# A change to a kernel

A Trainium2 kernel in Tile. Each change is traced through the code before it is run; then its result is given, and at the end why.

## The inputs

The reference program's inputs, by name, type and shape:

~~~text
x: float32 [2, 2048, 512]
cond_1024: float32 [2, 512]
L0_cond_Wm: float32 [512, 3072]
L0_cond_bm: float32 [3072]
L0_cond_Lam_re: float32 [128]
L0_cond_Lam_im: float32 [128]
L0_cond_B_re: float32 [128, 512]
L0_cond_B_im: float32 [128, 512]
L0_cond_C_re: float32 [512, 128]
L0_cond_C_im: float32 [512, 128]
L0_cond_D_diag: float32 [512]
L0_cond_log_step: float32 [128]
L0_cond_Wc: float32 [512, 1024]
L0_cond_bc: float32 [1024]
L0_cond_W1: float32 [512, 2048]
L0_cond_b1: float32 [2048]
L0_cond_W2: float32 [2048, 512]
L0_cond_b2: float32 [512]
L1_cond_ln_g: float32 [512]
L1_cond_ln_b: float32 [512]
L1_cond_Wg: float32 [512, 512]
L1_cond_bg: float32 [512]
L1_cond_Wb: float32 [512, 512]
L1_cond_bb: float32 [512]
L1_cond_Wqkv: float32 [1536, 512]
L1_cond_bqkv: float32 [1536]
L1_cond_Wp: float32 [512, 512]
L1_cond_bp: float32 [512]
L1_cond_W1: float32 [2048, 512]
L1_cond_b1: float32 [2048]
L1_cond_W2: float32 [512, 2048]
L1_cond_b2: float32 [512]
~~~

## The kernel

This version passes the check below. Parts that the changes do not touch are left out, as marked.

~~~python
from contextlib import ExitStack
import concourse.bass as bass
import concourse.tile as tile
from concourse import mybir
from concourse.masks import make_identity
from concourse._compat import with_exitstack
F32 = mybir.dt.float32
HALF = mybir.dt.float32r
I32 = mybir.dt.int32
AF = mybir.ActivationFunctionType
ALU = mybir.AluOpType
AX = mybir.AxisListType
PSUM = bass.MemoryType.PSUM
DRAM = bass.MemoryType.DRAM
P = 128
EPS = 1e-5
ROUND = 12582912.0
LOG2E = 1.4426950408889634
LN2_HI = 0.693359375
LN2_LO = -2.12194440e-4
TWO_OVER_PI = 0.6366197723675814
PIO2_1 = 1.5703125
PIO2_2 = 4.837512969970703125e-4
PIO2_3 = 7.54978995489188216e-8
N_MOD = 10
SHIFT_A, SCALE_A, GATE_A, SHIFT_F, SCALE_F, GATE_F, SCALE_C, SHIFT_C, GAMMA, BETA = range(N_MOD)
V_D, V_B1, V_B2, V_LNG, V_LNB, V_BQ, V_BK, V_BV, V_BP = 40, 44, 60, 64, 68, 72, 76, 80, 84
V_LRE, V_LIM, V_STEP = 88, 89, 90
N_VECS = 91
# ... lines 30 to 51 left out
):
    nc = tc.nc
    NB, L, D = x.shape
    KC = D // P
    CH = 512
    TT = CH // P
    NCH = L // CH
    FC = w1.shape[1] // P
    NH, HD = 16, 32
    NG = D // P
    NKT = L // P
    NQ = L // CH
    const = ctx.enter_context(tc.tile_pool(name="const", bufs=1))
    small = ctx.enter_context(tc.tile_pool(name="small", bufs=2))
    dpool = ctx.enter_context(tc.tile_pool(name="dpool", bufs=1, space=DRAM))
    vec = const.tile([P, N_VECS], F32, name="vec")
    nc.sync.dma_start(vec, vecs)
    cond = const.tile([P, KC, NB], F32, name="cond")
    nc.sync.dma_start(cond, condT.rearrange("(k p) b -> p k b", p=P))
    ident = const.tile([P, P], F32, name="ident")
    make_identity(nc, ident)
    cond_q = const.tile([P, KC, 32], F32, name="cond_q")
    nc.gpsimd.memset(cond_q, 0.0)
    nc.gpsimd.tensor_copy(cond_q[:, :, :NB], cond)
    four = const.tile([P, NB], F32, name="four")
    mod = const.tile([P, N_MOD, KC, NB], F32, name="mod")
    u_scale = const.tile([P, KC, NB], F32, name="u_scale")
    z_scale = const.tile([P, KC, NB], F32, name="z_scale")
    z_shift = const.tile([P, KC, NB], F32, name="z_shift")
    gate_b2 = const.tile([P, KC, NB], F32, name="gate_b2")
    r_scale = const.tile([P, KC, NB], F32, name="r_scale")
    r_shift = const.tile([P, KC, NB], F32, name="r_shift")
    s_scale = const.tile([P, KC, NB], F32, name="s_scale")
    s_shift = const.tile([P, KC, NB], F32, name="s_shift")
    x2 = [dpool.tile([L, D], F32, name=f"x2_{b}") for b in range(NB)]
    kd = [dpool.tile([2, D, L], F32, name=f"kd_{b}") for b in range(NB)]
    qd = [dpool.tile([2, D, L], F32, name=f"qd_{b}") for b in range(NB)]
    vd = [dpool.tile([L, D], F32, name=f"vd_{b}") for b in range(NB)]
    od = [dpool.tile([D, L], F32, name=f"od_{b}") for b in range(NB)]
    sd = [dpool.tile([NH, L], F32, name=f"sd_{b}") for b in range(NB)]
    invd = [dpool.tile([NH, L], F32, name=f"invd_{b}") for b in range(NB)]
    def per_feature(at):
        return vec[:, at : at + KC].unsqueeze(2).to_broadcast([P, KC, NB])
    def rsqrt(v, y, n):
        nc.vector.tensor_scalar(
            y.bitcast(I32), v.bitcast(I32), -0.5, float(0x5F3759DF), ALU.mult, ALU.add
        )
        for _ in range(3):
            a = small.tile([P, n], F32, name="rs_a", tag=f"rs_a{n}")
            nc.vector.tensor_mul(a, y, y)
            b = small.tile([P, n], F32, name="rs_b", tag=f"rs_b{n}")
            nc.vector.tensor_mul(b, a, v)
            c = small.tile([P, n], F32, name="rs_c", tag=f"rs_c{n}")
            nc.vector.tensor_scalar(c, b, -0.5, 1.5, ALU.mult, ALU.add)
            nc.vector.tensor_mul(y, y, c)
    def ln_stats(src, n, mean, rstd):
        mv = small.tile([P, n, 2], F32, name="ln_mv", tag=f"ln_mv{n}")
        for t in range(n):
            st = small.tile([P, 6], F32, name="ln_st", tag="ln_st", bufs=4)
            nc.vector.bn_stats(st, src[:, t, :])
            nc.vector.bn_aggr(mv[:, t, :], st)
        v = small.tile([P, n], F32, name="ln_v", tag=f"ln_v{n}")
        nc.vector.tensor_scalar(v, mv[:, :, 1], EPS, None, ALU.add)
        nc.vector.tensor_copy(mean, mv[:, :, 0])
        rsqrt(v, rstd, n)
    def normalise(dst, src, mean, rstd, t):
        nc.vector.tensor_scalar(
            dst, src, mean[:, t : t + 1], rstd[:, t : t + 1], ALU.subtract, ALU.mult
        )
    def to_features(dst, xn, scale, shift, b, k, psum, tag):
        pt = psum.tile([P, CH], F32, name="pt_tf", tag=tag)
        for t in range(TT):
            nc.tensor.transpose(pt[:, t * P : (t + 1) * P], xn[:, t, k * P : (k + 1) * P], ident)
        nc.scalar.activation(
            dst[:, k, :], pt, AF.Identity,
            bias=shift[:, k, b : b + 1], scale=scale[:, k, b : b + 1],
        )
    def halves(hi, lo, psum, bias):
        nc.scalar.activation(hi, psum, AF.Identity, bias=bias, scale=1.0)
        nc.vector.scalar_tensor_tensor(lo, psum, bias, hi.bitcast(F32), ALU.add, ALU.subtract)
    def along_rows(dst, cols, psum, tag):
        pt = psum.tile([P, CH], F32, name="pt_ar", tag=tag)
        for k in range(KC):
            nc.tensor.matmul(
                pt[:, k * P : (k + 1) * P], cols[k].to_broadcast([P, P]), ident,
                start=True, stop=True,
            )
        nc.scalar.copy(dst, pt)
    ctx.enter_context(tc.manual_schedule())
    early, late = ExitStack(), ExitStack()
    xnp = late.enter_context(tc.tile_pool(name="xnp", bufs=1))
    xlate = late.enter_context(tc.tile_pool(name="xlate", bufs=1))
    wlate = late.enter_context(tc.tile_pool(name="wlate", bufs=1))
    work1 = late.enter_context(tc.tile_pool(name="work", bufs=2))
    banks = [late.enter_context(tc.tile_pool(name="ps_a", bufs=1, space=PSUM))]
    banks.append(early.enter_context(tc.tile_pool(name="ps_b", bufs=1, space=PSUM)))
    ps1 = early.enter_context(tc.tile_pool(name="ps", bufs=2, space=PSUM, side="right"))
    xpool = early.enter_context(tc.tile_pool(name="xpool", bufs=1, side="right"))
    wts = early.enter_context(tc.tile_pool(name="wts", bufs=1, side="right"))
    s5c = early.enter_context(tc.tile_pool(name="s5c", bufs=1, side="right"))
    gates = early.enter_context(tc.tile_pool(name="gates", bufs=1, side="right"))
    feat = early.enter_context(tc.tile_pool(name="feat", bufs=1, side="right"))
    s5w = early.enter_context(tc.tile_pool(name="s5w", bufs=1, side="right"))
    class Banks:
        def tile(self, shape, dtype, name, tag=None):
            banks.append(banks.pop(0))
            return banks[-1].tile(shape, dtype, name=name, tag="ps")
    ones = Banks()
    order = [(b, c) for b in range(NB) for c in range(NCH)]
    index = {bc: i for i, bc in enumerate(order)}
    xt, xns, fts = {}, {}, {}
    def load_x(b, c):
        i = index[b, c] % 3
        xt[b, c] = (xlate if i == 1 else xpool).tile([P, TT, D], F32, name=f"x_{b}_{c}", tag=f"x{i}")
        nc.sync.dma_start(
            xt[b, c], x[b, c * CH : (c + 1) * CH, :].rearrange("(t p) d -> p t d", p=P)
        )
    sources = [(w_mod, 512 * i) for i in range(6)] + [(w_c, 0), (w_c, 512), (w_gT, 0), (w_bT, 0)]
    wms = {}
    def load_mod(m, pool, tag):
        src, at = sources[m]
        wms[m] = pool.tile([P, KC, D], F32, name=f"wm{m}", tag=tag)
        nc.sync.dma_start(wms[m], src[:, at : at + D].rearrange("(k p) f -> p k f", p=P))
    def modulate(pm, *ms, first=0):
        for i, m in enumerate(ms, first):
            w = wms.pop(m)
            pq = ps1.tile([P, D], F32, name="pq", tag="ph")
# ... lines 179 to 182 left out
            quarters = work1.tile([P, D], F32, name="quarters", tag="hid", bufs=3)
# ... lines 184 to 187 left out
    def modulated(pm, *ms):
        for i, m in enumerate(ms):
            at = slice(i * KC * NB, (i + 1) * KC * NB)
            nc.vector.tensor_tensor(
                mod[:, m], pm[:, at].rearrange("p (k b) -> p k b", b=NB), per_feature(4 * m), ALU.add
            )
# ... lines 194 to 196 left out
    br = s5w.tile([P, D], F32, name="br", tag="m2")
    bi = s5w.tile([P, D], F32, name="bi", tag="m3")
    c2_re = s5c.tile([P, D], F32, name="c2_re")
    c2_im = s5c.tile([P, D], F32, name="c2_im")
# ... lines 201 to 208 left out
    w1_sb = wts.tile([P, KC, FC * P], F32, name="w1_sb")
    w2_sb = wts.tile([P, FC, D], F32, name="w2_sb")
# ... lines 211 to 215 left out
    def col(name):
        return s5c.tile([P, 1], F32, name=name)
    def ts(dst, a, s1, s2, op0, op1=None):
        if op1 is None:
            nc.vector.tensor_scalar(dst, a, s1, None, op0)
        else:
            nc.vector.tensor_scalar(dst, a, s1, s2, op0, op1)
    def stt(dst, a, s, b, op0, op1):
        nc.vector.scalar_tensor_tensor(dst, a, s, b, op0, op1)
    def poly(dst, r, cs):
        ts(dst, r, cs[-1], None, ALU.mult)
        for c in reversed(cs[1:-1]):
            stt(dst, dst, c, r, ALU.add, ALU.mult)
        ts(dst, dst, cs[0], None, ALU.add)
    def exp_full(dst, a, n):
        q, k, r = col(f"{n}q"), col(f"{n}k"), col(f"{n}r")
        ts(q, a, 88.0, -87.0, ALU.min, ALU.max)
        ts(k, q, LOG2E, ROUND, ALU.mult, ALU.add)
        ts(k, k, ROUND, None, ALU.subtract)
        stt(r, k, -LN2_HI, q, ALU.mult, ALU.add)
        stt(r, k, -LN2_LO, r, ALU.mult, ALU.add)
        poly(dst, r, [1.0, 1.0, 1 / 2, 1 / 6, 1 / 24, 1 / 120, 1 / 720, 1 / 5040])
        e = s5c.tile([P, 1], I32, name=f"{n}e")
        ts(e, k, 127.0, 8388608.0, ALU.add, ALU.mult)
        nc.vector.tensor_mul(dst, dst, e.bitcast(F32))
# ... lines 241 to 258 left out
    half, odd, turn, sign, even = col("half"), col("odd"), col("turn"), col("sign"), col("even")
    ts(half, qk, 0.5, -0.25, ALU.mult, ALU.add)
    ts(half, half, ROUND, ROUND, ALU.add, ALU.subtract)
    stt(odd, half, -2.0, qk, ALU.mult, ALU.add)
    ts(turn, half, 0.5, -0.25, ALU.mult, ALU.add)
    ts(turn, turn, ROUND, ROUND, ALU.add, ALU.subtract)
    stt(sign, turn, -2.0, half, ALU.mult, ALU.add)
    ts(sign, sign, -2.0, 1.0, ALU.mult, ALU.add)
    ts(even, odd, -1.0, 1.0, ALU.mult, ALU.add)
    t_re = s5c.tile([P, CH], F32, name="t_re")
    t_im = s5c.tile([P, CH], F32, name="t_im")
# ... lines 270 to 278 left out
    def phases():
        n = 1
        ta = s5w.tile([P, CH], F32, name="ta", tag="m0")
        tb = s5w.tile([P, CH], F32, name="tb", tag="m1")
        while n < CH:
            neg = s5c.tile([P, 1], F32, name="neg")
# ... lines 285 to 306 left out
    bT_re = s5c.tile([P, KC, P], F32, name="bT_re")
    bT_im = s5c.tile([P, KC, P], F32, name="bT_im")
    bb_re = s5w.tile([P, D], F32, name="bb_re", tag="m4")
    bb_im = s5w.tile([P, D], F32, name="bb_im", tag="m5")
# ... lines 311 to 313 left out
    stt(bb_im, bi, k_re, bb_im, ALU.mult, ALU.add)
    nc.gpsimd.tensor_scalar(c2_re, c2_re, 2.0, None, ALU.mult)
    nc.gpsimd.tensor_scalar(c2_im, c2_im, -2.0, None, ALU.mult)
    gate, last, bus, hs, pos, hids = {}, {}, {}, {}, {}, {}
    def gate_row(b, name, cols):
        g = gates.tile([P, D], F32, name=f"{name}_{b}", tag=name)
        along_rows(g, [cols[:, k, b : b + 1] for k in range(KC)], ones, None)
        gate[b, name] = g
    def normalised(b, c):
        xc = xt[b, c]
        mean = small.tile([P, TT], F32, name="mean")
        rstd = small.tile([P, TT], F32, name="rstd")
        ln_stats(xc, TT, mean, rstd)
        xn = xnp.tile([P, TT, D], F32, name="xn")
        for t in range(TT):
            normalise(xn[:, t, :], xc[:, t, :], mean, rstd, t)
        xns[b, c] = xn
    def features(b, c, k, scale, shift, tag):
        if k == 0:
            fts[b, c] = (wlate if tag == "hT" else feat).tile([P, KC, CH], F32, name="fT", tag=tag)
        to_features(fts[b, c], xns[b, c], scale, shift, b, k, ones, None)
    def tag_of(b, c):
        return f"f{index[b, c] % 2}"
    def s5_features(b, c, k):
        features(b, c, k, u_scale, mod[:, SHIFT_A], tag_of(b, c))
    def s5_in(b, c):
        uT = fts.pop((b, c))
        bu = []
        for w in (bT_re, bT_im):
            pu = ones.tile([P, CH], F32, name="pu")
            for k in range(KC):
                nc.tensor.matmul(pu, w[:, k, :], uT[:, k, :], start=k == 0, stop=k == KC - 1)
            bu.append(pu)
        bus[b, c] = bu
    def s5_turn(b, c):
        bu = bus.pop((b, c))
        m = [s5w.tile([P, CH], F32, name=f"m{i}") for i in range(6)]
        nc.vector.tensor_mul(m[0], bu[0], t_re)
        nc.vector.tensor_mul(m[3], bu[0], t_im)
        nc.vector.tensor_mul(m[1], bu[1], t_im)
        nc.vector.tensor_mul(m[2], bu[1], t_re)
        nc.vector.tensor_add(m[0], m[0], m[1])
        nc.gpsimd.tensor_tensor(m[2], m[2], m[3], ALU.subtract)
        bus[b, c] = m
    def s5_scan(b, c):
        m = bus.pop((b, c))
        d = decay.to_broadcast([P, CH])
        for src, dst, i in ((0, 1, 0), (2, 3, 1)):
            first = 0.0 if c == 0 else last[b, i]
            nc.vector.tensor_tensor_scan(m[dst], d, m[src], first, ALU.mult, ALU.add)
        h_re, h_im = m[0], m[4]
        nc.vector.tensor_mul(m[0], m[1], t_re)
        nc.gpsimd.tensor_mul(m[4], m[1], t_im)
        nc.vector.tensor_mul(m[2], m[3], t_im)
        nc.gpsimd.tensor_mul(m[5], m[3], t_re)
        nc.vector.tensor_sub(h_re, m[0], m[2])
        nc.gpsimd.tensor_tensor(h_im, m[4], m[5], ALU.add)
        for i, h in enumerate((h_re, h_im)):
            keep = small.tile([P, 1], F32, name=f"last{i}")
            nc.vector.tensor_copy(keep, h[:, CH - 1 : CH])
            last[b, i] = keep
        hs[b, c] = h_re, h_im
    def s5_direct(b, c, tiles=range(TT)):
        xc, xn = xt[b, c], xns[b, c]
        for t in tiles:
            nc.gpsimd.tensor_tensor(xn[:, t, :], xn[:, t, :], gate[b, "r_scale"], ALU.mult)
            nc.gpsimd.tensor_tensor(xc[:, t, :], xc[:, t, :], gate[b, "r_shift"], ALU.add)
            nc.gpsimd.tensor_tensor(xc[:, t, :], xc[:, t, :], xn[:, t, :], ALU.add)
    def s5_out(b, c, t):
        xc = xt[b, c]
        h_re, h_im = hs[b, c]
        cols = slice(t * P, (t + 1) * P)
        pa = ones.tile([P, CH], F32, name="pa")
        nc.tensor.matmul(pa, h_re[:, cols], c2_re, start=True, stop=False)
        nc.tensor.matmul(pa, h_im[:, cols], c2_im, start=False, stop=True)
        g = work1.tile([P, D], F32, name="gated")
        nc.vector.tensor_mul(g, pa, gate[b, "gate_a"])
        nc.gpsimd.tensor_tensor(xc[:, t, :], xc[:, t, :], g, ALU.add)
    def ff_norm(b, c):
        normalised(b, c)
        for t in range(TT):
            nc.gpsimd.tensor_tensor(xt[b, c][:, t, :], xt[b, c][:, t, :], gate[b, "gb2"], ALU.add)
    def ff_features(b, c, k):
        features(b, c, k, z_scale, z_shift, tag_of(b, c))
    def ff_first(b, c, f):
        ph = ps1.tile([P, CH], F32, name="ph")
        for k in range(KC):
            nc.tensor.matmul(
                ph, w1_sb[:, k, f * P : (f + 1) * P], fts[b, c][:, k, :], start=k == 0, stop=k == KC - 1
            )
        hids[f] = work1.tile([P, CH], F32, name="hid", bufs=3)
        nc.scalar.activation(
            hids[f], ph, AF.Gelu_apprx_tanh, bias=vec[:, V_B1 + f : V_B1 + f + 1], scale=1.0
        )
    def ff_second(b, c, f):
        if f == 0:
            pos[b, c] = ps1.tile([P, TT, D], F32, name="po", bufs=1)
        hid = hids.pop(f)
        for t in range(TT):
            nc.tensor.matmul(
                pos[b, c][:, t, :], hid[:, t * P : (t + 1) * P], w2_sb[:, f, :],
                start=f == 0, stop=f == FC - 1,
            )
    def ff_out(b, c):
        xc, po = xt[b, c], pos.pop((b, c))
        for t in range(TT):
            g = work1.tile([P, D], F32, name="gated")
            nc.vector.tensor_mul(g, po[:, t, :], gate[b, "gate_f"])
            nc.gpsimd.tensor_tensor(xc[:, t, :], xc[:, t, :], g, ALU.add)
    def at_norm(b, c):
        normalised(b, c)
        xc = xt.pop((b, c))
        for t in range(TT):
            nc.gpsimd.tensor_tensor(xc[:, t, :], xc[:, t, :], bp_row, ALU.add)
        nc.sync.dma_start(x2[b][c * CH : (c + 1) * CH, :].rearrange("(t p) d -> p t d", p=P), xc)
    def at_features(b, c, k):
        features(b, c, k, s_scale, s_shift, "hT")
    def at_heads(b, c, i):
        w, bias, dst = ((wk, V_BK, kd[b]), (wq, V_BQ, qd[b]))[i // KC]
        g, hT = i % KC, fts[b, c]
        at = slice(c * CH, (c + 1) * CH)
        pk = ones.tile([P, CH], F32, name="pk")
        for k in range(KC):
            nc.tensor.matmul(
                pk, w[:, k, g * P : (g + 1) * P], hT[:, k, :], start=k == 0, stop=k == KC - 1
            )
        hi = work1.tile([P, CH], HALF, name="hi")
        lo = work1.tile([P, CH], HALF, name="lo", bufs=1)
        halves(hi, lo, pk, vec[:, bias + g : bias + g + 1])
        nc.sync.dma_start(dst[0, g * P : (g + 1) * P, at], hi.bitcast(F32))
        nc.sync.dma_start(dst[1, g * P : (g + 1) * P, at], lo.bitcast(F32))
    def at_values(b, c, t):
        pv = ones.tile([P, CH], F32, name="pv")
        for k in range(KC):
            nc.tensor.matmul(
                pv, fts[b, c][:, k, t * P : (t + 1) * P], wv[:, k, :], start=k == 0, stop=k == KC - 1
            )
        vt = work1.tile([P, D], F32, name="vt", tag="gated")
        nc.vector.tensor_add(vt, pv, bv_row)
        nc.sync.dma_start(vd[b][c * CH + t * P : c * CH + (t + 1) * P, :], vt)
    def s5_gates(b):
        gate_row(b, "r_scale", r_scale)
        gate_row(b, "r_shift", r_shift)
        gate_row(b, "gate_a", mod[:, GATE_A])
    start = order[0]
    spare = ps1.tile([P, TT, D], F32, name="spare", tag="po", bufs=1)
    modulate(spare[:, 0], SHIFT_A, SCALE_A)
    for dst, src in ((bT_re, bb_re), (bT_im, bb_im)):
        pb = ones.tile([P, CH], F32, name="pb")
        for k in range(KC):
            nc.tensor.transpose(pb[:, k * P : (k + 1) * P], src[:, k * P : (k + 1) * P], ident)
        nc.scalar.copy(dst.rearrange("p k q -> p (k q)"), pb)
    modulate(spare[:, 1], GATE_A)
    normalised(*start)
# ... lines 468 to 487 left out
    tmp = small.tile([P, KC, NB], F32, name="zs")
# ... lines 489 to 501 left out
    load_mod(9, wlate, "hT")
    load_x(*order[1])
    wkqv = []
    for name, src in (("wk", w_kT), ("wq", w_qT), ("wv", w_vT)):
        w = wlate.tile([P, KC, D], F32, name=name)
        nc.sync.dma_start(w, src.rearrange("(k p) f -> p k f", p=P))
        wkqv.append(w)
    wk, wq, wv = wkqv
    bv_row = wlate.tile([P, D], F32, name="bv_row")
    bp_row = wlate.tile([P, D], F32, name="bp_row")
    def rest_of_mod():
        pm = ones.tile([P, 2 * KC * NB], F32, name="pm")
        modulate(pm, GAMMA, BETA)
        modulated(pm, GAMMA, BETA)
        nc.vector.tensor_mul(s_scale, mod[:, GAMMA], per_feature(V_LNG))
        nc.vector.tensor_mul(s_shift, mod[:, GAMMA], per_feature(V_LNB))
        nc.vector.tensor_add(s_shift, s_shift, mod[:, BETA])
    def rows_of_biases():
        along_rows(bv_row, [vec[:, V_BV + k : V_BV + k + 1] for k in range(KC)], ones, None)
        along_rows(bp_row, [vec[:, V_BP + k : V_BP + k + 1] for k in range(KC)], ones, None)
    for i, now in enumerate(order):
        due = {(f, h): [] for f in range(FC + 1) for h in range(2)}
        ahead = order[i + 1] if i + 1 < len(order) else None
        behind = order[i - 1] if i else None
        def quarters_from(f, what, chunk):
            for k in range(KC):
                due[f + k // 2, k % 2].append((what, *chunk, k))
        if i == 0:
            due[1, 1].append((rest_of_mod,))
            due[2, 1].append((rows_of_biases,))
        if behind:
            due[0, 1].append((at_norm, *behind))
            quarters_from(2, at_features, behind)
            for j in range(2 * KC):
                due[4 + j, 1].append((at_heads, *behind, j))
            for t in range(TT):
                if ahead:
                    due[12 + t, 1].append((at_values, *behind, t))
        if ahead:
            if ahead[1] == 0:
                due[3, 0].append((s5_gates, ahead[0]))
                due[3, 1].append((gate_row, ahead[0], "gb2", gate_b2))
            due[3, 1].append((normalised, *ahead))
            quarters_from(5, s5_features, ahead)
            due[7, 1].append((s5_in, *ahead))
            due[7, 1].append((s5_turn, *ahead))
            due[8, 1].append((s5_scan, *ahead))
            due[8, 1].append((s5_direct, *ahead))
            quarters_from(10, s5_out, ahead)
            due[12, 0].append((ff_norm, *ahead))
            quarters_from(14, ff_features, ahead)
        if i + 2 < len(order):
            due[3, 1].append((load_x, *order[i + 2]))
        def run_due(at):
            for what, *args in due[at]:
                what(*args)
        for f in range(FC):
            ff_first(*now, f)
            run_due((f, 0))
            if f:
                ff_second(*now, f - 1)
            run_due((f, 1))
        ff_second(*now, FC - 1)
        ff_out(*now)
        if ahead and ahead[0] != now[0]:
            gate_row(ahead[0], "gate_f", mod[:, GATE_F])
    early.close()
    banks.pop(1 if banks[0].name == "ps_a" else 0)
    left = []
    for chunk in order[-2:]:
        for t in range(TT):
            left.append((at_values, *chunk, t))
    for j in range(2 * KC):
        left.insert(TT + j, (at_heads, *order[-1], j))
    for k in range(KC):
        left.insert(TT + k, (at_features, *order[-1], k))
    NX = 10
    NY = NKT - NX
    YW = NY * P // 2
    kpools = [ctx.enter_context(tc.tile_pool(name="kpool0", bufs=2, side="right"))]
    qpool = ctx.enter_context(tc.tile_pool(name="qpool", bufs=4, side="right"))
    ring = ctx.enter_context(tc.tile_pool(name="ring", bufs=21, side="right"))
    rows_r = ctx.enter_context(tc.tile_pool(name="rows_r", bufs=2, side="right"))
    ps = ctx.enter_context(tc.tile_pool(name="ps2", bufs=1, space=PSUM, side="right"))
    dsum = ctx.enter_context(tc.tile_pool(name="dsum", bufs=3, space=DRAM))
    ISQ = 1.0 / float(D) ** 0.5
    NPAIR = NH // 2
# ... lines 589 to 593 left out
    for n, (b, p, _) in enumerate(blocks):
        if (b, p) not in pairs:
            pairs.append((b, p))
            opens.append(n)
    pair_of = [pairs.index((b, p)) for b, p, _ in blocks]
    kst, qst, shifts, runs, tops = {}, {}, {}, {}, {}
    kept, probs, outs, ends = {}, {}, {}, {}
    def load_k(i):
        b, p = pairs[i]
        for e in range(2):
            f = slice(HD * (2 * p + e), HD * (2 * p + e + 1))
            ks = kpools[i % 2].tile([P, L], HALF, name="ks")
            for r in range(4):
                nc.sync.dma_start(ks[32 * r : 32 * r + 32, :].bitcast(F32), kd[b][r % 2, f, :])
            kst[i, e] = ks
    def load_q(n):
        b, p, c = blocks[n]
        qs = qpool.tile([P, 2, CH], HALF, name="qs")
        for e in range(2):
            f = slice(HD * (2 * p + e), HD * (2 * p + e + 1))
            for i in range(4):
                at = slice(32 * i, 32 * i + 32)
                nc.sync.dma_start(qs[at, e, :].bitcast(F32), qd[b][i // 2, f, c * CH : (c + 1) * CH])
        qst[n] = qs
    def load_v(i):
        b, p = pairs[i]
        for e in range(2):
            f = slice(HD * (2 * p + e), HD * (2 * p + e + 1))
            nc.sync.dma_start(vst[i % 2][:, :, 2 * e, :], vd[b][:, f].rearrange("(t p) d -> p t d", p=P))
    def raw_scores(n, kt):
        s = ps.tile([P, 2, CH], F32, name="s", bufs=2)
        for e in range(2):
            nc.tensor.matmul(
                s[:, e, :], kst[pair_of[n], e][:, kt * P : (kt + 1) * P], qst[n][:, e, :],
                start=True, stop=True,
            )
        return s
    def keep(n, kt):
        s = raw_scores(n, kt)
        x = ring.tile([P, 2, CH], F32, name="x")
        nc.scalar.copy(x, s)
        kept[n, kt] = x
        if kt == 1:
            runs[n] = rows_r.tile([P, 2, CH], F32, name="run")
        if kt > 0:
            nc.vector.tensor_tensor(runs[n], s, kept[n, 0] if kt == 1 else runs[n], ALU.max)
    def across(n, e, t):
        if (e, t) == (0, 0):
            tops[n] = small.tile([P, 2 * TT, 2], F32, name="top", bufs=3)
        m = ps.tile([P, 2, CH], F32, name="m")
        for i in range(2):
            k = NX * P + i * YW
            nc.tensor.matmul(
                m[:, i, :YW], qst[n][:, e, t * P : (t + 1) * P], kst[pair_of[n], e][:, k : k + YW],
                start=True, stop=True,
            )
        j = e * TT + t
        nc.vector.tensor_reduce(tops[n][:, j, 0:1], m[:, :, :YW], AX.XY, ALU.max, negate=True)
    def turn_run(n, e):
        pt = ps.tile([P, TT, P], F32, name="pt_run", tag="pt")
        for t in range(TT):
            nc.tensor.transpose(pt[:, t, :], runs[n][:, e, t * P : (t + 1) * P], ident)
        nc.vector.tensor_reduce(tops[n][:, e * TT : (e + 1) * TT, 1], pt, AX.X, ALU.max, negate=True)
        if e == 1:
            neg = small.tile([P, 2 * TT], F32, name="neg", bufs=3)
            nc.vector.tensor_reduce(neg, tops[n], AX.X, ALU.min)
            tops[n] = neg
            runs.pop(n)
    def spread(n):
        pt = ps.tile([P, CH], F32, name="pt_neg", tag="pt")
        nc.tensor.transpose(pt[: 2 * TT, :P], tops.pop(n), ident)
        row = small.tile([2 * TT, P], F32, name="neg_row")
        nc.scalar.copy(row, pt[: 2 * TT, :P])
        flat = dsum.tile([1, 2 * CH], F32, name="flat")
        nc.sync.dma_start(flat.rearrange("o (t p) -> (o t) p", p=P), row)
        shift = rows.tile([P, 2, CH], F32, name="shift")
        nc.sync.dma_start(shift.rearrange("p e q -> p (e q)"), flat.to_broadcast([P, 2 * CH]))
        shifts[n] = shift
    def take_off(n, kt):
        x = kept[n, kt]
        nc.gpsimd.tensor_tensor(x, x, shifts[n], ALU.add)
    def make(n, kt):
        s = raw_scores(n, kt)
        x = ppool.tile([P, 2, CH], F32, name="pT")
        nc.vector.tensor_tensor(x, s, shifts[n], ALU.add)
        kept[n, kt] = x
    def exponentials(n, kt):
        x = kept.pop((n, kt))
        nc.scalar.activation(x, x, AF.Exp)
        probs[n, kt] = x
    def weighted(n, kt, first, final):
        if first:
            outs[n] = ps_o.tile([P, CH], F32, name="o")
        x = probs.pop((n, kt))
        v = vst[pair_of[n] % 2]
        for e in range(2):
# ... lines 690 to 693 left out
        if final:
            b, p, c = blocks[n]
            raw = work.tile([P, CH], F32, name="raw")
            nc.scalar.copy(raw, outs.pop(n))
            cols = slice(c * CH, (c + 1) * CH)
            for e in range(2):
                j = 2 * p + e
                nc.sync.dma_start(sd[b][j : j + 1, cols], raw[32 + 32 * e : 33 + 32 * e, :])
            for e in range(2):
                j = 2 * p + e
                if n == len(blocks) - 1:
                    dst = ends["o"][1][64 + HD * e : 64 + HD * e + HD, 1, :]
                else:
                    dst = od[b][HD * j : HD * j + HD, cols]
                nc.sync.dma_start(dst, raw[96 * e : 96 * e + 32, :])
    held, ending = {}, {}
    def last_rows(b):
        g_row = rows.tile([P, D], F32, name="g_row", bufs=1)
        along_rows(g_row, [s_scale[:, k, b : b + 1] for k in range(KC)], ps, "pt")
        t_row = rows.tile([P, D], F32, name="t_row", bufs=1)
        along_rows(t_row, [s_shift[:, k, b : b + 1] for k in range(KC)], ps, "pt")
        ending[b] = g_row, t_row
    def fetch_sums(b, c, heads=slice(0, NH), width=64):
        src = sd[b][heads, c * CH : (c + 1) * CH].rearrange("h (s i) -> h s i", i=width)
        sm = small.tile([P, 64], F32, name="sm")
        rows_used = src.shape[0] * src.shape[1]
        nc.sync.dma_start(sm[:rows_used, :width], src)
        held[b, c, "sm"] = sm[:rows_used, :width]
    def invert(b, c, heads=slice(0, NH), width=64):
        sm = held.pop((b, c, "sm"))
        nc.vector.reciprocal(sm, sm)
        nc.sync.dma_start(invd[b][heads, c * CH : (c + 1) * CH].rearrange("h (s i) -> h s i", i=width), sm)
    def fetch(b, qt):
        at = slice(qt * P, (qt + 1) * P)
        o4 = work.tile([P, NG, P], F32, name="o4")
        nc.sync.dma_start(o4, od[b][:, at].rearrange("(g r) q -> r g q", r=P))
        by = work.tile([P, NG, P], F32, name="by")
        heads = invd[b][:, at].rearrange("(g j) q -> j g q", j=4)
        for j in range(4):
            nc.sync.dma_start(
                by[32 * j : 32 * j + 32, :, :], heads[j : j + 1, :, :].to_broadcast([32, NG, P])
            )
        xr = work.tile([P, D], F32, name="xr", bufs=3)
        nc.sync.dma_start(xr, x2[b][at, :])
        held[b, qt] = o4, by, xr
    def divide(b, qt):
        o4, by, xr = held[b, qt]
        nc.gpsimd.tensor_tensor(o4, o4, by, ALU.mult)
        held[b, qt] = o4, xr
    def project(b, qt, groups=tuple(range(NG))):
        o4, h, *py = held[b, qt]
        if py:
            py = py[0]
        elif len(groups) == NG:
            py = ps.tile([P, 2, CH], F32, name="py2", tag="m")[:, 0, :]
        else:
            py = ps.tile([P, CH], F32, name="py", tag="pt")
        for g in groups:
            nc.tensor.matmul(py, o4[:, g, :], wp[:, g, :], start=g == 0, stop=g == NG - 1)
        held[b, qt] = o4, h, py
        if groups[-1] == NG - 1:
            held[b, qt] = h, moments(h, py)
    def moments(h, py):
        nc.vector.tensor_add(h, py, h)
        st = small.tile([P, 6], F32, name="st3")
        nc.vector.bn_stats(st, h)
        mv = small.tile([P, 2], F32, name="mv3", bufs=4)
        nc.vector.bn_aggr(mv, st)
        return mv
    def deviation(b, qt):
        h, mv = held[b, qt]
        w = ps.tile([P, 3], F32, name="dev", tag="pt")
        v, c = w[:, 0:1], w[:, 1:2]
        half = small.tile([P, 1], F32, name="half3")
        y = small.tile([P, 1], F32, name="scale3", bufs=3)
        nc.vector.tensor_scalar(v, mv[:, 1:2], EPS, None, ALU.add)
        nc.vector.tensor_scalar(half, v, -0.5, None, ALU.mult)
        nc.vector.tensor_scalar(
            y.bitcast(I32), v.bitcast(I32), -0.5, float(0x5F3759DF), ALU.mult, ALU.add
        )
        for _ in range(3):
            nc.vector.tensor_scalar(c, y, y, half, ALU.mult, ALU.mult)
            nc.vector.scalar_tensor_tensor(y, c, 1.5, y, ALU.add, ALU.mult)
        shift = small.tile([P, 1], F32, name="shift3", bufs=3)
        nc.vector.tensor_scalar(c, mv[:, 0:1], y, None, ALU.mult)
        nc.vector.tensor_scalar(shift, c, -1.0, None, ALU.mult)
        held[b, qt] = h, y, shift
    def last_norm(b, qt):
        h, scale, shift = held[b, qt]
        z = ps.tile([P, CH], F32, name="z", tag="pt")
        nc.scalar.activation(z, h, AF.Identity, bias=shift, scale=scale)
        y = work.tile([P, D], F32, name="y")
        nc.vector.tensor_tensor(y, z, ending[b][0], ALU.mult)
        held[b, qt] = h, y
    def close(b, qt):
        h, y = held.pop((b, qt))
        nc.gpsimd.tensor_tensor(h, h, ending[b][1], ALU.add)
        nc.gpsimd.tensor_tensor(y, y, h, ALU.add)
        nc.sync.dma_start(out[b, qt * P : (qt + 1) * P, :], y)
    LB, LC = NB - 1, NQ - 1
    def spare(name):
        return ring.tile([P, 2, CH], F32, name=name, tag="x")
    def end_fetch():
        cols = slice(LC * CH, (LC + 1) * CH)
        ends["o"] = [spare("o01"), spare("o23")]
        ends["by"] = [spare("by01"), spare("by23")]
        ends["h"] = [spare("h01"), spare("h23")]
        for g in range(NG - 1):
            nc.sync.dma_start(ends["o"][g // 2][:, g % 2, :], od[LB][g * P : g * P + P, cols])
            end_divisors(range(4 * g, 4 * g + 4))
        for t in range(TT):
            at = slice((LC * TT + t) * P, (LC * TT + t + 1) * P)
            nc.sync.dma_start(ends["h"][t // 2][:, t % 2, :], x2[LB][at, :])
    def end_fetch_more():
        cols = slice(LC * CH, (LC + 1) * CH)
        nc.sync.dma_start(ends["o"][1][: P // 2, 1, :], od[LB][D - P : D - P // 2, cols])
    def end_divisors(heads):
        cols = slice(LC * CH, (LC + 1) * CH)
        for j in heads:
            at = slice(HD * (j % 4), HD * (j % 4) + HD)
            nc.sync.dma_start(
                ends["by"][j // 8][at, j // 4 % 2, :], invd[LB][j : j + 1, cols].to_broadcast([HD, CH])
            )
    def end_divide(g):
        o, by = ends["o"][g // 2][:, g % 2, :], ends["by"][g // 2][:, g % 2, :]
        nc.gpsimd.tensor_tensor(o, o, by, ALU.mult)
    def end_project(groups):
        if "py" not in ends:
            ends["py"] = [ps.tile([P, 2, CH], F32, name="py4", tag="s", bufs=2) for _ in range(2)]
        for t in range(TT):
            for g in groups:
                nc.tensor.matmul(
                    ends["py"][t // 2][:, t % 2, :], ends["o"][g // 2][:, g % 2, t * P : (t + 1) * P],
                    wp[:, g, :], start=g == 0, stop=g == NG - 1,
                )
    def end_last():
        late = slice(NH - 4, NH)
        fetch_sums(LB, LC, late, 32)
        invert(LB, LC, late, 32)
        end_divisors(range(NH - 4, NH))
        o, by = ends["o"][1][:, 1, :], ends["by"][1][:, 1, :]
        nc.vector.tensor_tensor(o, o, by, ALU.mult)
        end_project([NG - 1])
        g_row, t_row = ending[LB]
        mv = small.tile([P, TT, 2], F32, name="mv4")
        for t in range(TT):
            h, py = ends["h"][t // 2][:, t % 2, :], ends["py"][t // 2][:, t % 2, :]
            nc.vector.tensor_add(h, py, h)
            st = small.tile([P, 6], F32, name="st3")
            nc.vector.bn_stats(st, h)
            nc.vector.bn_aggr(mv[:, t, :], st)
        v = small.tile([P, TT], F32, name="v4")
        scale = small.tile([P, TT], F32, name="scale4")
        shift = small.tile([P, TT], F32, name="shift4")
        nc.vector.tensor_scalar(v, mv[:, :, 1], EPS, None, ALU.add)
        rsqrt(v, scale, TT)
        nc.vector.scalar_tensor_tensor(shift, mv[:, :, 0], -1.0, scale, ALU.mult, ALU.mult)
        for t in range(TT):
            qt = LC * TT + t
            h = ends["h"][t // 2][:, t % 2, :]
            y = ends["o"][t // 2][:, t % 2, :]
            nc.scalar.activation(y, h, AF.Identity, bias=shift[:, t : t + 1], scale=scale[:, t : t + 1])
            nc.gpsimd.tensor_tensor(h, h, t_row, ALU.add)
            nc.vector.tensor_tensor(y, y, g_row, ALU.mult)
            nc.vector.tensor_tensor(y, y, h, ALU.add)
            nc.sync.dma_start(out[LB, qt * P : (qt + 1) * P, :], y)
    AHEAD = 15
    NP = 8
    twice = (3, 7)
    keeps, m = [], 0
    for i in range(NP):
        w = 2 if i in twice else 1
        keeps.append(list(range(m, m + w)))
        m += w
    uses, kx, ky = [], 0, NX
    for i in range(NP):
        if (i + AHEAD) % NP in twice:
            uses.append([kx, kx + 1])
            kx += 2
        else:
            uses.append([kx, ky])
            kx += 1
            ky += 1
    assert m == NX and kx == NX and ky == NKT
    due = {}
    def after(j, what, *args):
        due.setdefault(j, []).append((what, args))
    N = len(blocks)
    FIRST = -AHEAD - 8
    OPEN = -4
    for i, n in enumerate(opens):
        free = NP * (max(m for m in range(N) if pair_of[m] == i - 2) + 1) if i > 1 else FIRST
        after(max(free, NP * n - AHEAD - 12), load_k, i)
        after(max(OPEN, NP * n - 9), load_v, i)
    for n in range(N):
        after(max(FIRST + 1 + n, NP * n - AHEAD - 6), load_q, n)
        after(NP * n - AHEAD + NP + 1, turn_run, n, 0)
        after(NP * n - AHEAD + NP + 3, turn_run, n, 1)
        after(NP * n - AHEAD + NP + 4, spread, n)
    for b in range(NB):
        for c in range(NQ):
            j = NP * (blocks.index((b, NPAIR - 1, c)) + 1) + 1
            if (b, c) == (LB, LC):
                most = slice(0, NH - 4)
                j = NP * (N - 1) - 2
                after(j - 3, fetch_sums, b, c, most)
                after(j - 1, invert, b, c, most)
                after(j + 1, end_fetch)
                after(NP * (N - 1) + 3, end_fetch_more)
                for g in range(NG - 1):
                    after(j + 5 + g, end_divide, g)
                after(NP * N + 2, end_project, list(range(NG - 1)))
                after(NP * N + 20, end_last)
                continue
            after(j, fetch_sums, b, c)
            after(j + 2, invert, b, c)
            if c == 0:
                after(j + 2, last_rows, b) if b == LB else after(NP * (NPAIR * NQ * (b + 1) + 2), last_rows, b)
            for t in range(TT):
                qt = c * TT + t
                if b == LB:
                    k = j + 3 + 2 * t
                    after(k + 3, project, b, qt)
                else:
                    k = NP * (NPAIR * NQ * (b + 1) + 2 + 3 * qt // 2) + 3
                    for g in range(NG):
                        after(k + 3 + g, project, b, qt, (g,))
                last = k + 3 if b == LB else k + 6
                after(k, fetch, b, qt)
                after(k + 2, divide, b, qt)
                after(last + 1, deviation, b, qt)
                after(last + 2, last_norm, b, qt)
                after(last + 3, close, b, qt)
    def run_due(j):
        for what, args in due.pop(j, ()):
            what(*args)
    def block_at(j):
        n, i = divmod(j, NP)
        return (n, i) if 0 <= n < N else (None, i)
    for j in range(FIRST, NP * N + 2):
        if j == OPEN:
            assert not left
            late.close()
            fixed = ctx.enter_context(tc.tile_pool(name="fixed", bufs=1))
            kpools.append(ctx.enter_context(tc.tile_pool(name="kpool1", bufs=2)))
            ppool = ctx.enter_context(tc.tile_pool(name="ppool", bufs=2))
            rows = ctx.enter_context(tc.tile_pool(name="rows", bufs=2))
            work = ctx.enter_context(tc.tile_pool(name="work2", bufs=2))
            ps_o = ctx.enter_context(tc.tile_pool(name="ps_o", bufs=1, space=PSUM))
            vst = [fixed.tile([P, NKT, 3, HD], F32, name=f"v{i}") for i in range(2)]
            for v in vst:
                nc.gpsimd.memset(v[:, :, 1, :], 1.0)
            wp = fixed.tile([P, KC, D], F32, name="wp")
        if j == 2:
            nc.sync.dma_start(wp, w_pT.rearrange("(k p) f -> p k f", p=P))
        if j == NP:
            nc.gpsimd.tensor_scalar(wp, wp, ISQ, None, ALU.mult)
        run_due(j)
        n, i = block_at(j + AHEAD)
        todo = list(keeps[i]) if n is not None else []
        now, k = block_at(j)
        if now is not None and uses[k][1] >= NX:
# ... lines 956 to 960 left out
        for kt in todo:
            keep(n, kt)
        if j == -AHEAD - 1:
            at_norm(*order[-1])
            pieces = TT
        elif -AHEAD <= j < -AHEAD + 2:
            pieces = 2
        elif j >= -AHEAD + 2:
            pieces = -(-len(left) // (OPEN - j)) if j < OPEN else 0
        else:
            pieces = 0
        for _ in range(pieces):
            what, *args = left.pop(0)
            what(*args)
        if now is not None:
            exponentials(now, uses[k][1])
        n, i = block_at(j + 1)
        if n is not None:
            for kt in uses[i]:
                if kt < NX:
                    take_off(n, kt)
        n, i = block_at(j - 1)
        if n is not None:
            for h, kt in enumerate(uses[i]):
                weighted(n, kt, i == 0 and h == 0, i == NP - 1 and h == 1)
    for j in sorted(due):
        run_due(j)
def kernel(**inputs):
    import numpy as np
# ... lines 990 to 993 left out
    def cols(v):
        return v.reshape(-1, P).T
    wqkv = a[o + "Wqkv"].reshape(16, 32, 3, 512)
    bqkv = a[o + "bqkv"].reshape(16, 32, 3)
# ... lines 998 to 1024 left out
    feeds = {f"in_{k}": np.ascontiguousarray(v) for k, v in feeds.items()}
    nc = bacc.Bacc("TRN2", target_bir_lowering=False, num_devices=1)
    args = [
        nc.dram_tensor(k, v.shape, mybir.dt.from_np(v.dtype), kind="ExternalInput").ap()
        for k, v in feeds.items()
    ]
    args.append(nc.dram_tensor("out_0", a["x"].shape, F32, kind="ExternalOutput").ap())
    with tile.TileContext(nc) as tc:
        tile_s5_block_then_sln_attention(tc, *args)
    return run_bass_kernel_spmd(nc, [feeds], core_ids=[0]).results[0]["out_0"]
~~~

## The check

Each version is built for the chip and then run in the instruction-level simulator with its race detector on. The run must end, and the outputs must be finite and agree with the reference within bounds. A version can fail by a data race, a semaphore race, a deadlock, NaN or inf, wrong values, a read of memory that it has not written, or a refusal by the build. The simulator fills memory that was never written with NaN and refuses most reads of bytes that still belong to an earlier tile. Tile gives a tile its slot at its first write; tiles of one tag take their slots in the order in which the code first writes them, while other ready work may be reordered; a deadlock over slots is found when the kernel is built.

## Change 1, to the kernel above

~~~diff
--- before.py
+++ after.py
@@ -442,14 +442,18 @@
         halves(hi, lo, pk, vec[:, bias + g : bias + g + 1])
         nc.sync.dma_start(dst[0, g * P : (g + 1) * P, at], hi.bitcast(F32))
         nc.sync.dma_start(dst[1, g * P : (g + 1) * P, at], lo.bitcast(F32))
-    def at_values(b, c, t):
+    def at_values(b, c, t, beside_norm=False):
         pv = ones.tile([P, CH], F32, name="pv")
         for k in range(KC):
             nc.tensor.matmul(
                 pv, fts[b, c][:, k, t * P : (t + 1) * P], wv[:, k, :], start=k == 0, stop=k == KC - 1
             )
         vt = work1.tile([P, D], F32, name="vt", tag="gated")
-        nc.vector.tensor_add(vt, pv, bv_row)
+        if beside_norm:
+            nc.scalar.copy(vt, pv)
+            nc.gpsimd.tensor_tensor(vt, vt, bv_row, ALU.add)
+        else:
+            nc.vector.tensor_add(vt, pv, bv_row)
         nc.sync.dma_start(vd[b][c * CH + t * P : c * CH + (t + 1) * P, :], vt)
     def s5_gates(b):
         gate_row(b, "r_scale", r_scale)
@@ -570,7 +574,7 @@
     left = []
     for chunk in order[-2:]:
         for t in range(TT):
-            left.append((at_values, *chunk, t))
+            left.append((at_values, *chunk, t, chunk != order[-1]))
     for j in range(2 * KC):
         left.insert(TT + j, (at_heads, *order[-1], j))
     for k in range(KC):
@@ -751,44 +755,47 @@
         for g in groups:
             nc.tensor.matmul(py, o4[:, g, :], wp[:, g, :], start=g == 0, stop=g == NG - 1)
         held[b, qt] = o4, h, py
-        if groups[-1] == NG - 1:
-            held[b, qt] = h, moments(h, py)
-    def moments(h, py):
+    def moments(b, qt):
+        o4, h, py = held[b, qt]
         nc.vector.tensor_add(h, py, h)
         st = small.tile([P, 6], F32, name="st3")
         nc.vector.bn_stats(st, h)
         mv = small.tile([P, 2], F32, name="mv3", bufs=4)
         nc.vector.bn_aggr(mv, st)
-        return mv
-    def deviation(b, qt):
-        h, mv = held[b, qt]
-        w = ps.tile([P, 3], F32, name="dev", tag="pt")
-        v, c = w[:, 0:1], w[:, 1:2]
-        half = small.tile([P, 1], F32, name="half3")
-        y = small.tile([P, 1], F32, name="scale3", bufs=3)
-        nc.vector.tensor_scalar(v, mv[:, 1:2], EPS, None, ALU.add)
-        nc.vector.tensor_scalar(half, v, -0.5, None, ALU.mult)
-        nc.vector.tensor_scalar(
-            y.bitcast(I32), v.bitcast(I32), -0.5, float(0x5F3759DF), ALU.mult, ALU.add
-        )
-        for _ in range(3):
+        ht = o4.rearrange("p g q -> p (g q)")
+        nc.gpsimd.tensor_tensor(ht, h, ending[b][1], ALU.add)
+        held[b, qt] = h, ht, mv
+    def deviation(b, qt, part):
+        h, ht, mv, *w = held[b, qt]
+        if part == 0:
+            dev = ps.tile([P, 3], F32, name="dev", tag="pt")
+            half = small.tile([P, 1], F32, name="half3")
+            y = small.tile([P, 1], F32, name="scale3", bufs=3)
+            v = dev[:, 0:1]
+            nc.vector.tensor_scalar(v, mv[:, 1:2], EPS, None, ALU.add)
+            nc.vector.tensor_scalar(half, v, -0.5, None, ALU.mult)
+            nc.vector.tensor_scalar(
+                y.bitcast(I32), v.bitcast(I32), -0.5, float(0x5F3759DF), ALU.mult, ALU.add
+            )
+        else:
+            dev, half, y = w
+        c = dev[:, 1:2]
+        for _ in range(1 + part):
             nc.vector.tensor_scalar(c, y, y, half, ALU.mult, ALU.mult)
             nc.vector.scalar_tensor_tensor(y, c, 1.5, y, ALU.add, ALU.mult)
-        shift = small.tile([P, 1], F32, name="shift3", bufs=3)
-        nc.vector.tensor_scalar(c, mv[:, 0:1], y, None, ALU.mult)
-        nc.vector.tensor_scalar(shift, c, -1.0, None, ALU.mult)
-        held[b, qt] = h, y, shift
+        if part == 0:
+            held[b, qt] = h, ht, mv, dev, half, y
+        else:
+            shift = small.tile([P, 1], F32, name="shift3", bufs=3)
+            nc.vector.tensor_scalar(c, mv[:, 0:1], y, None, ALU.mult)
+            nc.vector.tensor_scalar(shift, c, -1.0, None, ALU.mult)
+            held[b, qt] = h, ht, y, shift
     def last_norm(b, qt):
-        h, scale, shift = held[b, qt]
-        z = ps.tile([P, CH], F32, name="z", tag="pt")
-        nc.scalar.activation(z, h, AF.Identity, bias=shift, scale=scale)
+        h, ht, scale, shift = held.pop((b, qt))
         y = work.tile([P, D], F32, name="y")
-        nc.vector.tensor_tensor(y, z, ending[b][0], ALU.mult)
-        held[b, qt] = h, y
-    def close(b, qt):
-        h, y = held.pop((b, qt))
-        nc.gpsimd.tensor_tensor(h, h, ending[b][1], ALU.add)
-        nc.gpsimd.tensor_tensor(y, y, h, ALU.add)
+        nc.scalar.activation(y, h, AF.Identity, bias=shift, scale=scale)
+        nc.gpsimd.tensor_tensor(y, y, ending[b][0], ALU.mult)
+        nc.gpsimd.tensor_tensor(y, y, ht, ALU.add)
         nc.sync.dma_start(out[b, qt * P : (qt + 1) * P, :], y)
     LB, LC = NB - 1, NQ - 1
     def spare(name):
@@ -878,13 +885,15 @@
     due = {}
     def after(j, what, *args):
         due.setdefault(j, []).append((what, args))
+    def closing(j, what, *args):
+        due.setdefault(j + 0.5, []).append((what, args))
     N = len(blocks)
     FIRST = -AHEAD - 8
     OPEN = -4
     for i, n in enumerate(opens):
         free = NP * (max(m for m in range(N) if pair_of[m] == i - 2) + 1) if i > 1 else FIRST
-        after(max(free, NP * n - AHEAD - 12), load_k, i)
-        after(max(OPEN, NP * n - 9), load_v, i)
+        after(max(free, NP * n - AHEAD - 7) if i > 1 else max(FIRST, NP * n - AHEAD - 7), load_k, i)
+        after(max(OPEN + 2, NP * n - 9), load_v, i)
     for n in range(N):
         after(max(FIRST + 1 + n, NP * n - AHEAD - 6), load_q, n)
         after(NP * n - AHEAD + NP + 1, turn_run, n, 0)
@@ -914,16 +923,18 @@
                 if b == LB:
                     k = j + 3 + 2 * t
                     after(k + 3, project, b, qt)
+                    after(k + 3, moments, b, qt)
                 else:
                     k = NP * (NPAIR * NQ * (b + 1) + 2 + 3 * qt // 2) + 3
                     for g in range(NG):
                         after(k + 3 + g, project, b, qt, (g,))
+                    closing(k + 6, moments, b, qt)
                 last = k + 3 if b == LB else k + 6
                 after(k, fetch, b, qt)
                 after(k + 2, divide, b, qt)
-                after(last + 1, deviation, b, qt)
-                after(last + 2, last_norm, b, qt)
-                after(last + 3, close, b, qt)
+                closing(last + 1, deviation, b, qt, 0)
+                closing(last + (1 if b == LB else 2), deviation, b, qt, 1)
+                after(last + 4, last_norm, b, qt)
     def run_due(j):
         for what, args in due.pop(j, ()):
             what(*args)
@@ -974,6 +985,7 @@
             what(*args)
         if now is not None:
             exponentials(now, uses[k][1])
+        run_due(j + 0.5)
         n, i = block_at(j + 1)
         if n is not None:
             for kt in uses[i]:
~~~

### Trace

1. The hunks in order.
 - `at_values` gains `beside_norm`: `pv` (PSUM) is copied by ScalarE into `vt`, and GpSimd adds `bv_row`.
 - `left` passes that flag.
 - `moments` becomes a step of its own, and writes `ht` over `o4`.
 - `deviation` is split in two parts that share `dev` (tag "pt").
 - `last_norm` drops `z` and absorbs `close`.
 - `closing` uses keys at j + 0.5, and a `run_due(j + 0.5)` runs after `exponentials`.
 - `load_k` and `load_v` move later.
 - `moments`, `deviation` and `last_norm` get new times.

2. `at_values`. ScalarE reads `pv` in PSUM and writes SBUF; GpSimd touches only `vt` and `bv_row`, both SBUF, so the rule that GpSimd has no PSUM access holds. The tuple `(at_values, *chunk, t, chunk != order[-1])` unpacks to b, c, t, flag. The later `left.insert(TT + j, ...)` calls still go after the first four entries. The store of `vt` follows the tracked add. Legal.

3. `load_k` and `load_v`. For i = 0, n = 0: `max(FIRST, -22)` gives -22, against a first `keep` at j = -15 and `load_q` at -21. For i > 1 the `free` bound stays, and NP·n - 22 is 7 steps ahead of the block's first score at NP·n - 15. `load_v` for i = 0 runs at max(-2, -9) = -2; `vst` exists from j = -4 and the first `weighted` comes at j = 1. These loads precede their reads. The block list is partly hidden, so i = 1 cannot be dated, but its new time is later than its old one, and `kpools[1]` is no nearer to missing.

4. Half keys. The loop runs integers to NP·N + 1, and each trip calls `run_due(j + 0.5)`; keys beyond are drained by `for j in sorted(due)`, which places 0.5 after the integer. Does any key fall before its producer? For b < LB, `project` of the last group is at k+6, `moments` at k+6.5, `deviation` at k+7.5 and k+8.5, `last_norm` at k+10. For b = LB: `project` and `moments` at k+3 (appended in that order), both parts at k+4.5, `last_norm` at k+7. The tuples in `held` match: (o4, h, py), (h, ht, mv), (h, ht, mv, dev, half, y), (h, ht, y, shift).

5. Newton steps: `range(1 + part)` gives 1 + 2 = 3, as before. `c` is column 1 of `dev`, rewritten each time. Values agree.

6. `ending[b][1]` is now read in `moments`. For b < LB, `last_rows` is at 8(…+2) and the first `moments` is at that + 9.5. For LB it is at j+2 against j+6. Written first.

7. The one-slot tag "pt", with `dev` held over two trips when b < LB. k is 3 modulo 8, so `py` is read at phase 1.5, before `turn_run` at phase 2. `dev` lives from 2.5 to 3.5, before the second `turn_run` at 4 and `spread` at 5. Nothing else printed for "pt" lands between (`project` is at 6, 7, 0, 1). For LB both parts run together. No overlap appears.

8. `o4` slots for b < LB. `work` has bufs=2, and `ht = o4.rearrange(...)` extends the life of `o4` to `last_norm` at k+10. k advances by 8·(3·qt//2): 0, 8, 24, 32. The tiles live 0 to 10, 8 to 18, 24 to 34: never more than two. Fine.

9. `o4` slots for b = LB. Here k = j+3+2t. Call t=0's time K. The fetches are at K, K+2, K+4, K+6. The first `o4` is last read by `nc.gpsimd.tensor_tensor(y, y, ht, ALU.add)` in `last_norm(0)`, at last+4 = K+7. Formerly its last reader was `project` at K+3, before the third fetch at K+4. Now the third `o4` is written at K+4 while tiles 0 and 1 both have readers to come (K+7, K+9). Two slots, three tiles.

10. Does this merely delay the third fetch? `divide(b, 2)` runs at K+6 on GpSimd and reads the third `o4`, so it waits for that DMA. The DMA waits for the slot of tile 0, hence for GpSimd's add of `last_norm(0)` at K+7. That add stands behind `divide(2)` on GpSimd, whose queue is strict FIFO per core. The cycle is: divide(2), fetch(2), last_norm(0), divide(2). Could the scheduler lift `last_norm(0)` above the divide? The body is under `tc.manual_schedule()`, which points to the written order being kept; free reordering would be the only escape.

11. `xr` has bufs=3 and shows the same overrun. `h` of t=0 is read by the activation in `last_norm` at K+7, but t=3's `xr` is fetched at K+6. Formerly `close(0)` at K+6 was appended to `due` before `fetch(3)`, just freeing it. So a second slot wait on later work exists on this path.

12. Remaining places. `y` has two slots, is written and stored within one step, and steps are 2 apart. `scale3` and `shift3`, three slots each, live from K+4.5 to K+7, so at most two tiles overlap. `ht` is written by GpSimd after the project matmuls that read `o4`, a tracked hazard. SBUF does not grow.

13. Weighing. Arithmetic, PSUM slots and operand rules hold. The last batch element's `o4` ring needs three slots at K+4 and has two, and the GpSimd order closes a cycle, on every schedule that keeps the written order. The forecast is a slot deadlock found at the build. The remaining doubt is whether the scheduler may move `last_norm` ahead of the blocked divide.

Verdict before the run: it deadlocks (chance of passing: 14 in 100).

### Result

The version deadlocked.

~~~text
DeadlockException: Deadlock detected!
Tile o4_19951 (needed by I-19952, InstDMACopy from kernel.py::733) is waiting for a slot of tag 'o4' (without tag= or offset=, a tile's tag is its name) of pool 'work2' (bufs=2); all of that tag's slots are held by o4_19822, o4_19885.
If the tiles on a line above must be live at the same time, raise bufs= for their tag or give some of them another tag.
  line 1044, in kernel: with tile.TileContext(nc) as tc:
~~~

## Trying a fix

Steps 9 and 10 found it: o4_19951 is the third fetch of the last batch element, at K+4. o4_19822 and o4_19885 hold both slots until `last_norm` at K+7 and K+9. The repair must also close step 11's `xr` overrun at K+6.

~~~diff
--- before.py
+++ after.py
@@ -933,7 +933,7 @@
                 after(k, fetch, b, qt)
                 after(k + 2, divide, b, qt)
-                closing(last + 1, deviation, b, qt, 0)
-                closing(last + (1 if b == LB else 2), deviation, b, qt, 1)
-                after(last + 4, last_norm, b, qt)
+                closing(last + (0 if b == LB else 1), deviation, b, qt, 0)
+                closing(last + (0 if b == LB else 2), deviation, b, qt, 1)
+                after(last + (1 if b == LB else 4), last_norm, b, qt)
     def run_due(j):
         for what, args in due.pop(j, ()):
~~~

For LB, `deviation` now runs at K+3.5 and `last_norm` at K+4, appended before the third fetch, so two `o4` slots suffice; `xr` is free before K+6. No SBUF is added, where large tiles already take about 202 KiB. `dev` stays within one trip, and earlier batch elements keep their times. Remaining risks are the hidden `blocks` order, on which the handover between values of c rests, and a second fault that the deadlock hid. Chance of passing: 87 in 100.

The patched version passed the check.

The pass confirms that two `o4` slots suffice with `last_norm` at K+4; the patched version was not run on a chip. The patch cures the fault and gives up, for LB, the change's spacing between `moments`, `deviation` and `last_norm`. The `xr` half was not tested alone, and no step shows a cycle through it, so the try's "must" for `xr` is not settled. The message names the tag but not the batch element; the patch changes times only for LB, so its pass puts the fault in that branch. That `o4_19951` is the fetch of t = 2 is likely, not stated. The handover between values of c cannot be counted from the printed lines.

## Why change 1 failed

A slot is granted to a new tile only after its holder's last access, which the message and the code bear out. Tag `o4` of `work2` has two slots. Before the change `close` added into `h`, so `project` was the last reader of `o4` and came one step before the third fetch. The alias `ht = o4.rearrange("p g q -> p (g q)")`, together with `last_norm` at K+7, put the last reader three steps after that fetch. The patch keeps the alias and moves the reader. The late release alone would be a delay; it is a deadlock because the GpSimd add that releases the slot stands behind `divide` of the third tile.

On a chip. The build stops while the instructions are being ordered, so no program exists and nothing reaches a chip.

The trace in hindsight. The forecast was right, and by the real cause. Step 9 decided it, with step 10 closing the cycle. Step 8's count for the earlier batch elements also holds: lives 0 to 10, 8 to 18, 24 to 34.

Step 10's reading that `tc.manual_schedule()` keeps the written order was an inference; the result settles that no reordering rescued the slot. Step 3 leaned on the left-out block list for i = 1. The other slot wait, step 11's `xr` overrun at K+6 against K+7, was not run on its own, and whether it would deadlock or only delay a load is open; the patched version lacks it, since `last_norm` moves to K+4, two steps before that fetch.

To carry over. When a change reuses a ring tile as scratch for a later stage or delays its last reader, recount for each schedule branch how many tiles of that tag are live at the next fetch, against `bufs`. A count above `bufs` only delays the fetch, unless the access that frees the slot waits, directly or not, for work that needs the new tile. Here the branch with tile fetches 2 steps apart failed, while the branch with starts at least 8 apart had room.
